# Two cross-attention layers, each followed by a top-2 mixture of experts

A Trainium2 kernel in raw Bass, and a series of changes to it. Each change is traced through the code, then its result is given.

The kernel takes 32 tiles of 128 tokens through a softmax cross-attention layer and a second attention layer, each followed by routing to two of eight experts; layer 1 adds two shared experts. Every engine has its own program, and `sweep` unrolls the first and last rounds of a loop and runs the middle as `Fori`, and `live(k)` says whether the tile that lags or leads the round by k exists. Most working buffers come in pairs chosen by `t.par`, and products that need more precision are split into high and low parts. Named semaphores, one increment per tile or group, order every hand-over; `after` skips counts of zero or less. Normalized rows are kept in `xn_sb`, scattered by Pool into expert order in DRAM, multiplied expert by expert with a weight slice chosen through `expert_reg`, and gathered back.

## The inputs

The reference program's inputs, by name, type and shape:

~~~text
x: float32 [32, 128, 128]
ctx_1024: float32 [32, 77, 128]
L0_xattn_Wq: float32 [128, 128]
L0_xattn_bq: float32 [128]
L0_xattn_Wk: float32 [128, 128]
L0_xattn_bk: float32 [128]
L0_xattn_Wv: float32 [128, 128]
L0_xattn_bv: float32 [128]
L0_xattn_Wo: float32 [128, 128]
L0_xattn_bo: float32 [128]
L0_ffn_Wg: float32 [8, 128]
L0_ffn_W1: float32 [8, 256, 128]
L0_ffn_b1: float32 [8, 256]
L0_ffn_W2: float32 [8, 256, 128]
L0_ffn_b2: float32 [8, 256]
L0_ffn_W3: float32 [8, 128, 256]
L0_ffn_b3: float32 [8, 128]
L1_xattn_Wq: float32 [128, 128]
L1_xattn_bq: float32 [128]
L1_xattn_Wk: float32 [128, 128]
L1_xattn_bk: float32 [128]
L1_xattn_Wv: float32 [128, 128]
L1_xattn_bv: float32 [128]
L1_xattn_Wp: float32 [128, 128]
L1_xattn_bp: float32 [128]
L1_ffn_rW: float32 [128, 8]
L1_ffn_rb: float32 [8]
L1_ffn_W1: float32 [8, 128, 512]
L1_ffn_b1: float32 [8, 512]
L1_ffn_W2: float32 [8, 512, 128]
L1_ffn_b2: float32 [8, 128]
L1_ffn_sW1: float32 [2, 128, 512]
L1_ffn_sb1: float32 [2, 512]
L1_ffn_sW2: float32 [2, 512, 128]
L1_ffn_sb2: float32 [2, 128]
~~~

## The kernel

This version passes the check below. Parts that the changes do not touch are left out, as marked.

~~~python
import numpy as np
import concourse.bass as bass
from concourse import mybir
from contextlib import ExitStack
F32 = mybir.dt.float32
F32R = mybir.dt.float32r
BF16 = mybir.dt.bfloat16
F16 = mybir.dt.float16
I32 = mybir.dt.int32
ALU = mybir.AluOpType
ACT = mybir.ActivationFunctionType
AX = mybir.AxisListType
P = 128
NT = 32
NK = 77
H = 16
DH = P // H
HG = 4
NG = H // HG
E = 8
TOPK = 2
NSH = 2
NPAIR = NT * TOPK
NR = NPAIR + E
F0, F1 = 256, 512
UP = 512
# ... lines 27 to 30 left out
BC = UP + P
QUAD = 4
ZR = 4
SCALE = float(1.0 / np.sqrt(np.float32(DH)))
EPS = 1e-5
BIG = 3.0e38
K_ID = 0
K_TRI = K_ID + P
K_PAIR = K_TRI + P
K_SAME = K_PAIR + P
K_BD = K_SAME + P
K_H16 = K_BD + P
K_H4 = K_H16 + H
K_REV = K_H4 + HG
K_LT = K_REV + E
K_LE = K_LT + E * E
K_TILE = K_LE + E * E
K_N = K_TILE + NR
# ... lines 49 to 65 left out
class Tile:
    def __init__(self, j, off, step=2):
        self.n = step * j + off
        self.half = step // 2 * j + off // 2
        self.par = off % 2
        self.j, self.off, self.step = j, off, step
    def __add__(self, k):
        return Tile(self.j, self.off + k, self.step)
def sweep(eng, n, ahead, behind, body, step=2):
    first = behind + 2
    first += (1 - first) % step
    last = n - ahead
    last -= (last - first) % step
    for u in range(-ahead, first):
        body(Tile(0, u), lambda k: 0 <= u + k < n)
    with eng.Fori(first // step, last // step) as j:
        for off in range(1, step + 1):
            body(Tile(j, off, step), lambda k: True)
    for u in range(last, n + behind):
        body(Tile(0, u), lambda k: 0 <= u + k < n)
def after(eng, sem, count):
    if isinstance(count, int) and count <= 0:
        return
    eng.wait_ge(sem, count)
def apart(eng, sem):
    eng.sem_inc(sem, 1)
def build(nc, a, out):
    ctx = ExitStack()
    with ctx:
        sems = {}
        def S(name):
            if name not in sems:
                sems[name] = ctx.enter_context(nc.semaphore(name))
            return sems[name]
        def sb(name, shape, dt=F32):
            return ctx.enter_context(nc.sbuf_tensor(name, shape, dt))
# ... lines 102 to 164 left out
        def kvm(t):
            return kvm_all[:, bass.ds(t.n * (P + H), P + H)]
# ... lines 167 to 202 left out
        bank = [ctx.enter_context(nc.psum_tensor(f"bank{i}", [P, 512], F32)) for i in range(8)]
        xs_dram = nc.dram_tensor("xs_sorted", (NR * P, P), F32).ap()
        ys_dram = nc.dram_tensor("ys_sorted", (NR * P, P), F32).ap()
        block = ctx.enter_context(nc.Block())
        SWEEPS = [dict(l=0, n=NR, f=F0, shared=None, base=0),
                  dict(l=1, n=NT, f=F1, shared=0, base=NR),
                  dict(l=1, n=NR, f=F1, shared=None, base=NR + NT),
                  dict(l=1, n=NT, f=F1, shared=1, base=2 * NR + NT)]
        for s in SWEEPS:
            assert s["base"] % 2 == 0
        def by_head(ap):
            return ap.rearrange("p (h d) -> p h d", d=DH)
        def cols(s):
            return W0C if s["l"] == 0 else W1C
        @block.sync
        def _(sp):
            sp.dma_start(cst[:], a["cst"]).then_inc(S("cst_in"), 16)
# ... lines 220 to 224 left out
            def biases(l, first, names):
                for i, n in enumerate(names):
                    sp.dma_start(bias[:, first + i, :], a[n].partition_broadcast(P)).then_inc(S(f"bias_in{l}"), 16)
# ... lines 228 to 252 left out
            def feed(l, wsrc, c):
                def body(u, live):
# ... lines 255 to 257 left out
                    if live(0):
                        after(sp, S(f"w_split{l}"), u.n - 1)
                        sp.dma_start(w_st[:, u.par, 0:c], wsrc[:, bass.ds(u.n * c, c)])\
                            .then_inc(S(f"w_in{l}{u.par}"), 16)
                    if l == 0 and isinstance(u.n, int) and u.n <= 2:
                        if u.n < 0:
# ... lines 264 to 295 left out
            def store(u, live):
                sp.wait_ge(S("x_final"), u.n + 1)
                sp.dma_start(out[bass.ds(u.n, 1)].rearrange("o s d -> s (o d)"),
                             x_sb[:, bass.ds(u.n, 1), :].rearrange("p o d -> p (o d)")).then_inc(S("stored"), 16)
            sweep(sp, NT, 0, 0, store)
            sp.wait_ge(S("stored"), 16 * NT)
        @block.gpsimd
        def _(pool):
            g = nc.gpsimd
            g.memset(zeros[:], 0.0).then_inc(S("zeros_set"), 1)
            g.memset(half_neg[:], -0.5).then_inc(S("pool_const"), 1)
            for i in range(2):
                g.memset(vpart[i][:, :, 0, DH:DH + 1], 1.0).then_inc(S("pool_const"), 1)
                g.memset(vpart[i][:, :, 1:3, DH:DH + 1], 0.0).then_inc(S("pool_const"), 1)
                g.memset(qz[i][:], 0.0).then_inc(S("pool_const"), 1)
                g.memset(ctxT[i][:, NK:P], 0.0).then_inc(S("pool_const"), 1)
            pool.wait_ge(S("pool_const"), 9)
            pool.wait_ge(S("bias_in0"), 16 * 4)
            pool.wait_ge(S("cst_in"), 16)
            def split_biases(step):
                if step == 0:
                    pool.wait_ge(S("b_in"), 32)
                    g.tensor_copy(b_part[0][:], b_st).then_inc(S("b_split"), 1)
                    return
                pool.wait_ge(S("b_split"), step)
                if step == 1:
                    g.tensor_tensor(b_rest, b_st, b_part[0][:], ALU.subtract).then_inc(S("b_split"), 1)
                elif step == 2:
                    g.tensor_copy(b_part[1][:], b_rest).then_inc(S("b_split"), 1)
                else:
                    g.tensor_tensor(b_part[2][:], b_rest, b_part[1][:], ALU.subtract).then_inc(S("b_split"), 1)
            def inverse_std(tag, w, t):
                pool.wait_ge(S(f"{tag}_var"), t.n + 1)
                apart(pool, S("pool_apart"))
                g.tensor_scalar(vareps[w][t.par][:], meanv[w][t.par][:, 1:2], EPS, None, ALU.add)\
                    .then_inc(S(f"{tag}_eps"), 1)
                pool.wait_ge(S(f"{tag}_eps"), t.n + 1)
                g.tensor_tensor(rstd[w][t.par][:], vareps[w][t.par][:], half_neg[:], ALU.pow)\
                    .then_inc(S(f"{tag}_rstd"), 1)
            def split_weights(l, c, t):
                if l == 0:
                    pool.wait_ge(S(f"w_in{l}{t.par}"), 16 * (t.half + 1))
                    g.tensor_copy(w_r[:, 0, bass.ds(t.n * c, c)], w_st[:, t.par, 0:c]).then_inc(S(f"w_half{l}"), 1)
                pool.wait_ge(S(f"w_half{l}"), t.n + 1)
                g.tensor_tensor(w_r[:, 1, bass.ds(t.n * c, c)], w_st[:, t.par, 0:c],
                                w_r[:, 0, bass.ds(t.n * c, c)].bitcast(F32), ALU.subtract)\
                    .then_inc(S(f"w_split{l}"), 1)
            def residual_bias(l, b, normed, t):
                pool.wait_ge(S(normed), t.n + 1)
                xt = x_sb[:, bass.ds(t.n, 1), :].rearrange("p o d -> p (o d)")
                g.tensor_tensor(xt, xt, bias[:, b, :], ALU.add).then_inc(S(f"x_bias{l}"), 1)
            def attention0(u, live):
                if live(-2):
                    t = u + -2
                    pool.wait_ge(S("o_raw0"), t.n + 1)
                    after(pool, S("ox_done"), t.n - 1)
                    g.tensor_tensor(o[t.par][:], oraw[t.par][:], bias[:, 0, :], ALU.add).then_inc(S("o_ready0"), 1)
                if live(-3):
                    inverse_std("lne0", 1, u + -3)
                if live(1):
                    t = u + 1
                    pool.wait_ge(S("kf_ready"), t.n + 1)
                    after(pool, S("s_done"), NG * (t.n - 1))
                    g.tensor_tensor(kblk[t.par][:], kf[t.par][:].unsqueeze(1).to_broadcast([P, HG, NK]),
                                    cst[:, K_H4:K_REV].unsqueeze(2).to_broadcast([P, HG, NK]), ALU.mult)\
                        .then_inc(S("kblk_ready"), 1)
                if live(0):
                    pool.wait_ge(S("v_rest"), u.n + 1)
                    after(pool, S("pv_done"), NG * (u.n - 1))
                    apart(pool, S("pool_apart"))
                    vr = vrest[u.par][:].rearrange("k (h d) -> k h d", d=DH)
                    g.tensor_copy(vpart[u.par][:, :, 1, 0:DH], vr).then_inc(S("v_part2"), 1)
                    pool.wait_ge(S("v_part2"), u.n + 1)
                    g.tensor_tensor(vpart[u.par][:, :, 2, 0:DH], vr, vpart[u.par][:, :, 1, 0:DH], ALU.subtract)\
                        .then_inc(S("v_ready"), 1)
                if live(2):
                    inverse_std("ln0", 0, u + 2)
                if live(-1):
                    residual_bias(0, 1, "xn_ready0", u + -1)
                if live(0):
                    split_weights(0, C0, u)
                if isinstance(u.n, int) and 1 <= u.n <= 4:
                    split_biases(u.n - 1)
            sweep(pool, NT, 2, 3, attention0)
            def scatter(l):
                pool.wait_ge(S("slots"), l + 1)
                if l == 0:
                    for i in range(2):
                        g.memset(qkv[i][:, 3 * P:3 * P + 1], 1.0).then_inc(S("v_ones"), 1)
                    pool.wait_ge(S("xs_zeroed"), 16 * (NR // ZR))
                for t in range(NT):
                    for c in range(TOPK):
                        g.indirect_dma_start(xs_dram, bass.IndirectOffsetOnAxis(
                            ap=slot_i[:, TOPK * t + c:TOPK * t + c + 1], axis=0), xn_sb[:, t, :], None)\
                            .then_inc(S(f"rows{l}"), 16)
            def gather(l, t):
# ... lines 392 to 397 left out
                else:
                    g.tensor_copy(idx[t.par][:], slot_i[:, bass.ds(TOPK * t.n, TOPK)]).then_inc(S(f"ga_idx{l}"), 1)
                    pool.wait_ge(S(f"ga_idx{l}"), t.n + 1)
                    apart(pool, S("pool_apart"))
# ... lines 402 to 428 left out
        def _(act):
            s_ = nc.scalar
            act.wait_ge(S("bias_in0"), 16 * 4)
            act.wait_ge(S("pool_const"), 9)
            def copy_out(dst, src):
                return s_.activation(dst, src, ACT.Copy)
            def attention0(u, live):
                def exps(t, gr):
                    G = NG * t.n + gr
                    src = bank[2 + gr % 2][0:NK, :].rearrange("k (h q) -> k h q", h=HG)
                    act.wait_ge(S("t_done"), G + 1)
                    after(act, S("p_split"), G - NG + 1)
                    s_.activation(pT[gr], src, ACT.Exp, scale=SCALE)
                    after(act, S("pv_done"), G - NG + 1)
                    s_.activation(p_hi[gr][:], src, ACT.Exp, scale=SCALE).then_inc(S("exp_done"), 1)
                if live(-1):
                    exps(u + -1, 2)
                if live(1):
                    t = u + 1
                    act.wait_ge(S("kx_done"), t.n + 1)
                    after(act, S("qT_done"), t.n - 1)
                    copy_out(xnT[t.par][:], bank[4][:, 0:P]).then_inc(S("xnT_ready0"), 1)
                    after(act, S("kblk_ready"), t.n - 1)
                    s_.activation(kf[t.par][:], bank[4][:, P:P + NK], ACT.Identity, bias=qk_col[:, 1:2])\
                        .then_inc(S("kf_ready"), 1)
                if live(0):
                    act.wait_ge(S("v_done"), u.n + 1)
                    after(act, S("pv_done"), NG * (u.n - 1))
                    copy_out(vpart[u.par][:, :, 0, 0:DH], bank[4][0:NK, 2 * P:3 * P].rearrange("k (h d) -> k h d", d=DH))\
                        .then_inc(S("v_part1"), 1)
                if live(-1):
                    exps(u + -1, 3)
                if live(-2) or live(-4):
                    w = u + -2
                    c = slice(0 if live(-2) else P, 2 * P if live(-4) else P)
                    act.wait_ge(S("ox_done"), w.n + 1)
                    after(act, S("pl_done"), w.n - 1)
                    copy_out(oxT[w.par][:, c], bank[7][:, c]).then_inc(S("ox_ready"), 1)
                if live(0):
                    exps(u, 0)
                if live(1):
                    t = u + 1
                    act.wait_ge(S("qT_done"), t.n + 1)
                    after(act, S("s_done"), NG * (t.n - 1))
                    for gr in range(NG):
                        r = slice(32 * gr, 32 * gr + 32)
                        last = s_.activation(qz[t.par][r, gr, :], bank[4][r, 3 * P:4 * P], ACT.Identity,
                                             bias=qk_col[r, 0:1])
                    last.then_inc(S("qT_ready"), 1)
                if live(0):
                    exps(u, 1)
            sweep(act, NT, 1, 4, attention0)
            def gate_exp(l):
                act.wait_ge(S("delta"), l + 1)
                s_.activation(exd[:], delta[:], ACT.Exp).then_inc(S("exd"), 1)
            def experts(s):
                b, nf = s["base"], s["f"]
                def body(u, live):
                    if live(-1):
                        t = u + -1
                        act.wait_ge(S("hT_done"), b + t.n + 1)
                        after(act, S("down_done"), b + t.n - 1)
                        copy_out(hTh[t.par][:, 0:nf], bank[2 + t.par][:, 0:nf]).then_inc(S("hTh_ready"), 1)
                    if live(1):
                        t = u + 1
                        act.wait_ge(S("xT_done"), b + t.n + 1)
                        after(act, S("up_done"), b + t.n - 1)
                        copy_out(xh[t.par][:], bank[6][:, 0:P]).then_inc(S("xh_ready"), 1)
                    if live(0):
                        act.wait_ge(S("up_done"), b + u.n + 1)
                        if s["l"] == 0:
                            after(act, S("h_ready"), b + u.n - 1)
                            s_.activation(hs[u.par][:], bank[u.par][:, 0:F0], ACT.Silu).then_inc(S("silu_done"), 1)
                        else:
                            after(act, S("hT_done"), b + u.n - 1)
                            s_.activation(hh[u.par][:], bank[u.par][:], ACT.Gelu).then_inc(S("h_ready"), 1)
                sweep(act, s["n"], 1, 1, body)
            gate_exp(0)
            def context1(u, live):
                act.wait_ge(S("c_sub"), u.n + 1)
                after(act, S("c_soft"), u.n - 1)
                s_.activation(fexp[u.par][:, P:2 * P], fsub[u.par][:, P:2 * P], ACT.Exp).then_inc(S("c_exp"), 1)
            sweep(act, NT, 0, 0, context1)
            experts(SWEEPS[0])
            def attention1(u, live):
# ... lines 514 to 517 left out
                if live(0):
                    act.wait_ge(S("qsT_done"), u.n + 1)
                    after(act, S("num_done"), u.n - 1)
                    after(act, S("oT_ready1"), u.n - 1)
                    copy_out(qsT[u.par][:], bank[3][:, 0:P]).then_inc(S("qsT_ready"), 1)
                if live(-2):
                    t = u + -2
                    act.wait_ge(S("xeT_done1"), t.n + 1)
                    after(act, S("logit_done1"), t.n - 1)
                    copy_out(xeT[t.par], bank[7][:, 0:P]).then_inc(S("xeT_ready1"), 1)
                if live(2):
                    t = u + 2
                    act.wait_ge(S("xnT_done1"), t.n + 1)
                    after(act, S("q1_done"), t.n - 1)
                    copy_out(xnT[t.par][:], bank[0][:, 0:P]).then_inc(S("xnT_ready1"), 1)
                if live(-2):
                    t = u + -2
                    act.wait_ge(S(f"w_in1{t.par}"), 16 * (t.half + 1))
                    act.wait_ge(S("num_done"), t.n + 1)
                    copy_out(w_r[:, 0, bass.ds(t.n * C1, C1)], w_st[:, t.par, 0:C1]).then_inc(S("w_half1"), 1)
            act.wait_ge(S("down_done"), NR)
            sweep(act, NT, 2, 2, attention1)
            gate_exp(1)
            for s in SWEEPS[1:]:
                experts(s)
        @block.vector
        def _(dve):
            v = nc.vector
            dve.wait_ge(S("cst_in"), 16)
            v.tensor_copy(tri[:], cst[:, K_TRI:K_PAIR]).then_inc(S("dve_const"), 1)
            v.tensor_copy(pairm[:], cst[:, K_PAIR:K_SAME]).then_inc(S("dve_const"), 1)
            v.tensor_copy(same[:], cst[:, K_SAME:K_BD]).then_inc(S("dve_const"), 1)
            v.memset(ones_b[:], 1.0).then_inc(S("dve_const"), 1)
            v.memset(ones_3[:], 1.0).then_inc(S("dve_const"), 1)
            dve.wait_ge(S("bias_in0"), 16 * 4)
            dve.wait_ge(S("pool_const"), 9)
            def xt(t):
                return x_sb[:, bass.ds(t.n, 1), :].rearrange("p o d -> p (o d)")
            def ln_stats(tag, w, t):
                apart(dve, S("dve_apart"))
                v.bn_stats(stats[w][t.par][:], xt(t)).then_inc(S(f"{tag}_stats"), 1)
                dve.wait_ge(S(f"{tag}_stats"), t.n + 1)
                apart(dve, S("dve_apart"))
                v.bn_aggr(meanv[w][t.par][:], stats[w][t.par][:]).then_inc(S(f"{tag}_var"), 1)
            def ln_apply(tag, w, t, dst):
                dve.wait_ge(S(f"{tag}_rstd"), t.n + 1)
                return v.tensor_scalar(dst, xt(t), meanv[w][t.par][:, 0:1], rstd[w][t.par][:],
                                       ALU.subtract, ALU.mult)
            def expert_input(l, t):
                after(dve, S(f"xeT_done{l}"), t.n - 1)
                ln_apply(f"lne{l}", 1, t, xe[t.par][:]).then_inc(S(f"xe_ready{l}"), 1)
                v.tensor_scalar(xn_sb[:, bass.ds(t.n, 1), :].rearrange("p o d -> p (o d)"), xt(t),
                                meanv[1][t.par][:, 0:1], rstd[1][t.par][:], ALU.subtract, ALU.mult)\
                    .then_inc(S(f"xn_kept{l}"), 1)
            def add_projection(l, bnk, t):
                dve.wait_ge(S(f"proj_done{l}"), t.n + 1)
                dve.wait_ge(S(f"x_bias{l}"), t.n + 1)
                v.tensor_tensor(xt(t), xt(t), bnk, ALU.add).then_inc(S(f"x_added{l}"), 1)
                dve.wait_ge(S(f"x_added{l}"), t.n + 1)
            def attention0(u, live):
                def scores(gr):
                    G = NG * u.n + gr
                    sc = bank[gr % 2][:, 0:HG * NK].rearrange("q (h k) -> q h k", h=HG)
                    dve.wait_ge(S("s_done"), G + 1)
                    v.reduce_max(smax[gr % 2][:], sc, AX.X).then_inc(S("s_max"), 1)
                    dve.wait_ge(S("s_max"), G + 1)
                    after(dve, S("t_done"), G - 1)
                    v.tensor_tensor(sm[gr % 2][:], sc, smax[gr % 2][:].unsqueeze(2).to_broadcast([P, HG, NK]),
                                    ALU.subtract).then_inc(S("s_sub"), 1)
                def split(t, gr):
                    G = NG * t.n + gr
                    dve.wait_ge(S("exp_done"), G + 1)
                    after(dve, S("pv_done"), G - NG + 1)
                    v.tensor_tensor(p_lo[gr][:], pT[gr], p_hi[gr][:], ALU.subtract).then_inc(S("p_split"), 1)
                if live(-2):
                    t = u + -2
                    ov = osum[t.par]
                    dve.wait_ge(S("pv_done"), NG * (t.n + 1))
                    v.reduce_sum(ov[:], bank[5 + t.par][:, 0:3 * H * (DH + 1)]
                                 .rearrange("q (h c d) -> q h d c", h=H, c=3), AX.X).then_inc(S("o_sum"), 1)
# ... lines 598 to 600 left out
                    after(dve, S("o_ready0"), t.n - 1)
                    v.tensor_tensor(oraw[t.par][:].rearrange("q (h d) -> q h d", h=H), ov[:, :, 0:DH],
                                    rden[t.par][:].unsqueeze(2).to_broadcast([P, H, DH]), ALU.mult)\
                        .then_inc(S("o_raw0"), 1)
                if live(0):
                    scores(0)
                if live(-1):
                    split(u + -1, 1)
                if live(0):
                    dve.wait_ge(S("v_part1"), u.n + 1)
                    after(dve, S("v_ready"), u.n - 1)
                    v.tensor_tensor(vrest[u.par][:].rearrange("k (h d) -> k h d", d=DH),
                                    bank[4][0:NK, 2 * P:3 * P].rearrange("k (h d) -> k h d", d=DH),
                                    vpart[u.par][:, :, 0, 0:DH], ALU.subtract).then_inc(S("v_rest"), 1)
                if live(-3) or live(-5):
                    w = u + -3
                    dve.wait_ge(S("pl_done"), w.n + 1)
                if live(-5):
                    t = u + -5
                    lgt = lg[:, bass.ds(t.n, 1), :].rearrange("p o e -> p (o e)")
                    v.tensor_copy(lgt, bank[7][:, 3 * P:3 * P + E])\
                        .then_inc(S("lg_ready0"), 1)
                    if not live(-3):
                        dve.wait_ge(S("lg_ready0"), t.n + 1)
                if live(-3):
                    t = u + -3
                    dve.wait_ge(S("x_bias0"), t.n + 1)
                    v.tensor_tensor(xt(t), xt(t), bank[7][:, 2 * P:3 * P], ALU.add).then_inc(S("x_added0"), 1)
                    dve.wait_ge(S("x_added0"), t.n + 1)
                    ln_stats("lne0", 1, t)
                if live(0):
                    scores(1)
                if live(-1):
                    split(u + -1, 2)
                if live(2):
                    t = u + 2
                    if isinstance(t.n, int) and t.n == 0:
                        dve.wait_ge(S("x_in0"), 16)
                    if isinstance(t.n, int) and t.n == 2:
                        dve.wait_ge(S("x_in"), 16)
                    ln_stats("ln0", 0, t)
                if live(0):
                    scores(2)
                if live(-1):
                    split(u + -1, 3)
                if live(-3):
                    t = u + -3
                    after(dve, S("ox_done"), t.n + 1)
                    ln_apply("lne0", 1, t, xe[t.par][:]).then_inc(S("xe_ready0"), 1)
                    v.tensor_scalar(xn_sb[:, bass.ds(t.n, 1), :].rearrange("p o d -> p (o d)"), xt(t),
                                    meanv[1][t.par][:, 0:1], rstd[1][t.par][:], ALU.subtract, ALU.mult)\
                        .then_inc(S("xn_kept0"), 1)
                if live(0):
                    scores(3)
                    split(u, 0)
                if live(2):
                    t = u + 2
                    after(dve, S("kx_done"), t.n - 1)
                    ln_apply("ln0", 0, t, xn[t.par][:]).then_inc(S("xn_ready0"), 1)
            sweep(dve, NT, 2, 5, attention0)
            def route(l):
                count = [0]
                link_sem = S(f"route{l}")
                def link(ins):
                    count[0] += 1
                    ins.then_inc(link_sem, 1)
                    dve.wait_ge(link_sem, count[0])
                def over_e(ap):
                    return ap.unsqueeze(2).to_broadcast([P, NT, E])
                rev = cst[:, K_REV:K_LT].unsqueeze(1).to_broadcast([P, NT, E])
                dve.wait_ge(S(f"lg_ready{l}"), NT)
                src = lg
                for c in range(TOPK):
                    link(v.reduce_max(top[:, c, :], src[:], AX.X))
                    link(v.tensor_tensor(eqs[:], src[:], over_e(top[:, c, :]), ALU.is_equal))
                    link(v.tensor_tensor(eqs[:], eqs[:], rev, ALU.mult))
                    link(v.reduce_max(first[:, c, :], eqs[:], AX.X))
                    link(v.tensor_tensor(oh[:, :, c, :], rev, over_e(first[:, c, :]), ALU.is_equal))
                    if c == 0:
                        link(v.tensor_scalar(eqs[:], oh[:, :, 0, :], -BIG, None, ALU.mult))
                        link(v.tensor_tensor(lg2[:], eqs[:], lg[:], ALU.add))
                        src = lg2
                v.tensor_tensor(delta[:], top[:, 1, :], top[:, 0, :], ALU.subtract).then_inc(S("delta"), 1)
                dve.wait_ge(S("colsum"), l + 1)
                link(v.tensor_copy(csum[:], bank[7][:, 0:4].unsqueeze(2).to_broadcast([P, 4, P])))
                v.tensor_copy(ones_b[:], ones_b[:]).then_inc(S("csum"), 1)
                dve.wait_ge(S("counts"), l + 1)
                link(v.tensor_scalar(cnt[:], bank[7][:, 16:16 + E], float(P - 1), None, ALU.add))
                link(v.tensor_copy(cnt_i[:], cnt[:]))
                link(v.tensor_single_scalar(til_i[:], cnt_i[:], 7, ALU.arith_shift_right))
                link(v.tensor_copy(til[:], til_i[:]))
                tb = til[:].unsqueeze(1).to_broadcast([P, E, E])
                for i, (k, dst) in enumerate(((K_LT, t_start), (K_LE, t_end))):
                    link(v.tensor_tensor(tmp64[:, i], tb, cst[:, k:k + E * E].rearrange("p (a b) -> p a b", a=E),
                                         ALU.mult))
                    link(v.reduce_sum(dst[:], tmp64[:, i], AX.X))
                link(v.tensor_scalar(row0[:], t_start[:], float(P), None, ALU.mult))
                link(v.tensor_tensor(posn[:], bank[5][:].rearrange("p (c e) -> p c e", e=E),
                                     row0[:].unsqueeze(1).to_broadcast([P, NPAIR, E]), ALU.add))
                link(v.tensor_tensor(posn[:], posn[:], oh[:].rearrange("p t c e -> p (t c) e"), ALU.mult))
                link(v.reduce_sum(slot[:], posn[:], AX.X))
                v.tensor_copy(slot_i[:], slot[:]).then_inc(S("slots"), 1)
                link(v.tensor_tensor(ecmp[:], t_end[0:1, :].unsqueeze(1).to_broadcast([1, NR, E]),
                                     cst[0:1, K_TILE:K_TILE + NR].unsqueeze(2).to_broadcast([1, NR, E]), ALU.is_le))
                link(v.reduce_sum(eacc[:], ecmp[:], AX.X))
                link(v.tensor_scalar(eacc[:], eacc[:], float(E - 1), None, ALU.min))
                v.tensor_copy(e_i[:], eacc[:]).then_inc(S("emap"), 1)
                dve.wait_ge(S("exd"), l + 1)
                link(v.tensor_scalar(wsum[:], exd[:], 1.0, None, ALU.add))
                link(v.reciprocal(gate[:, :, 0], wsum[:]))
                link(v.tensor_tensor(gate[:, :, 1], exd[:], gate[:, :, 0], ALU.mult))
            def experts(s):
                b, nf = s["base"], s["f"]
                def body(u, live):
                    if live(-1):
                        t = u + -1
                        dve.wait_ge(S("hTh_ready"), b + t.n + 1)
                        v.tensor_tensor(hTl[t.par][:, 0:nf], bank[2 + t.par][:, 0:nf], hTh[t.par][:, 0:nf].bitcast(F32),
                                        ALU.subtract).then_inc(S("hTl_ready"), 1)
                    if live(1):
                        t = u + 1
                        dve.wait_ge(S("xh_ready"), b + t.n + 1)
                        v.tensor_tensor(xl[t.par][:], bank[6][:, 0:P], xh[t.par][:].bitcast(F32), ALU.subtract)\
                            .then_inc(S("xl_ready"), 1)
                    if live(0) and s["l"] == 0:
                        dve.wait_ge(S("silu_done"), b + u.n + 1)
                        after(dve, S("hT_done"), b + u.n - 1)
                        v.tensor_tensor(hh[u.par][:, 0:F0], hs[u.par][:], bank[u.par][:, F0:2 * F0], ALU.mult)\
                            .then_inc(S("h_ready"), 1)
                    if live(2) and s["shared"] is not None:
                        t = u + 2
                        after(dve, S("xT_done"), b + t.n - 1)
                        v.tensor_copy(xr[t.par][:], xn_sb[:, bass.ds(t.n, 1), :].rearrange("p o d -> p (o d)"))\
                            .then_inc(S("xr_copied"), 1)
                    if live(-2):
                        t = u + -2
                        dve.wait_ge(S("down_done"), b + t.n + 1)
                        bk = bank[4 + t.par]
                        if s["shared"] is not None:
                            v.scalar_tensor_tensor(xt(t), bk[:, 0:P], 1.0 / NSH, xt(t), ALU.mult, ALU.add)\
                                .then_inc(S("y_half"), 1)
                            dve.wait_ge(S("y_half"), s["shared"] * NT + t.n + 1)
                            v.scalar_tensor_tensor(xt(t), bk[:, P:2 * P], 1.0 / NSH, xt(t), ALU.mult, ALU.add)\
                                .then_inc(S("y_ready"), 1)
                        else:
                            after(dve, S(f"y_out{s['l']}{t.par}"), 16 * t.half)
                            v.reduce_sum(ysb[t.par][:], bk[:, 0:2 * P].rearrange("p (a d) -> p d a", a=2), AX.X)\
                                .then_inc(S("y_ready"), 1)
                    if s["shared"] == 1 and live(-6):
                        dve.wait_ge(S("y_ready"), b + u.n - 6 + 1)
                        combine(1, u + -6, "x_final")
                sweep(dve, s["n"], 2, 6 if s["shared"] == 1 else 2, body)
            def combine(l, t, done):
                dve.wait_ge(S(f"yg_in{l}{t.par}"), 32 * (t.half + 1))
                for c in range(TOPK):
                    v.scalar_tensor_tensor(xt(t), yg[t.par][:, c, :], gate[:, bass.ds(t.n, 1), c], xt(t),
                                           ALU.mult, ALU.add).then_inc(S(f"comb{l}" if c == 0 else done), 1)
                    dve.wait_ge(S(f"comb{l}" if c == 0 else done), t.n + 1)
            route(0)
# ... lines 760 to 770 left out
            def context1(u, live):
# ... lines 772 to 780 left out
                if live(0):
                    dve.wait_ge(S("kc_done"), u.n + 1)
                    after(dve, S("kvp_done"), u.n - 1)
                    v.tensor_tensor(qkv[u.par][:, P:3 * P], bank[u.par][:, 0:2 * P],
                                    bias[:, 3:5, :].rearrange("p i d -> p (i d)"), ALU.add).then_inc(S("c_bias"), 1)
                    dve.wait_ge(S("c_bias"), u.n + 1)
                    k = by_head(qkv[u.par][:, P:2 * P])
# ... lines 788 to 796 left out
            def attention1(u, live):
# ... lines 798 to 812 left out
                if live(-1):
                    t = u + -1
                    dve.wait_ge(S("num_done"), t.n + 1)
                    v.reciprocal(rden[t.par][:], bank[4][:, P:P + H]).then_inc(S("rden1"), 1)
                    dve.wait_ge(S("rden1"), t.n + 1)
# ... lines 818 to 824 left out
                if live(-1):
# ... lines 826 to 828 left out
                    after(dve, S("proj_done1"), t.n - 1)
                    v.tensor_tensor(oT[t.par], bank[5][:, 0:P], qsT[t.par][:], ALU.add).then_inc(S("oT_ready1"), 1)
                if live(2):
                    t = u + 2
# ... lines 833 to 838 left out
                if live(-2):
                    t = u + -2
                    dve.wait_ge(S("logit_done1"), t.n + 1)
                    v.tensor_tensor(lg[:, bass.ds(t.n, 1), :].rearrange("p o e -> p (o e)"), bank[7][:, 2 * P:2 * P + E],
                                    rb[:], ALU.add).then_inc(S("lg_ready1"), 1)
                if live(-1):
                    t = u + -1
                    add_projection(1, bank[6][:, 0:P], t)
                    ln_stats("lne1", 1, t)
            sweep(dve, NT, 3, 2, attention1)
            route(1)
            for s in SWEEPS[1:]:
                experts(s)
        @block.tensor
        def _(pe):
            mm = nc.tensor.matmul
            pe.wait_ge(S("cst_in"), 16)
            pe.wait_ge(S("wa_in0"), 16 * 5)
            pe.wait_ge(S("dve_const"), 5)
            def one(out_, l_, r_):
                return mm(out_, l_, r_, start=True, stop=True)
            def turn(out_, in_):
                return nc.tensor.transpose(out_, in_, ident)
            def attention0(u, live):
                def scores(gr):
                    G = NG * u.n + gr
                    if gr == 0:
                        pe.wait_ge(S("qT_ready"), u.n + 1)
                        pe.wait_ge(S("kblk_ready"), u.n + 1)
                    after(pe, S("s_sub"), G - 1)
                    one(bank[gr % 2][:, 0:HG * NK], qz[u.par][:, gr, :],
                        kblk[u.par][:].rearrange("p h k -> p (h k)")).then_inc(S("s_done"), 1)
                def turns(t, gr):
                    G = NG * t.n + gr
                    pe.wait_ge(S("s_sub"), G + 1)
                    after(pe, S("exp_done"), G - 1)
                    for h in range(HG):
                        last = turn(bank[2 + gr % 2][0:NK, h * P:(h + 1) * P], sm[gr % 2][:, h, :])
                    last.then_inc(S("t_done"), 1)
                def values(t, gr):
                    if gr == 0:
                        pe.wait_ge(S("v_ready"), t.n + 1)
                        after(pe, S("o_sum"), t.n - 1)
                    pe.wait_ge(S("p_split"), NG * t.n + gr + 1)
                    for h in range(HG):
                        hd = HG * gr + h
                        w = 3 * (DH + 1)
                        vp = vpart[t.par][:, hd, :, :].rearrange("k c d -> k (c d)")
                        mm(bank[5 + t.par][:, hd * w:(hd + 1) * w], p_hi[gr][:, h, :], vp, start=True, stop=False)
                        last = mm(bank[5 + t.par][:, hd * w:(hd + 1) * w], p_lo[gr][:, h, :], vp, start=False, stop=True)
                    last.then_inc(S("pv_done"), 1)
                prev = u + -1
                if live(-1):
# ... lines 892 to 898 left out
                if live(1):
                    t = u + 1
                    pe.wait_ge(S("xn_ready0"), t.n + 1)
                    pe.wait_ge(S(f"ctx_in0{t.par}"), 16 * (t.half + 1))
                    turn(bank[4][:, 0:P], xn[t.par][:])
                    one(bank[4][:, P:P + NK], wa[:, 1, :], ctxT[t.par][:, 0:NK]).then_inc(S("kx_done"), 1)
# ... lines 905 to 970 left out
            def experts(s):
                b, nf, wc = s["base"], s["f"], cols(s)
                nb = nf // P
                def expert(t):
                    if s["shared"] is not None:
                        return E + s["shared"]
                    return pe.snap(expert_reg[t.off % QUAD], min_val=0, max_val=E - 1)
                def body(u, live):
                    if live(-1):
                        t = u + -1
                        pe.wait_ge(S("h_ready"), b + t.n + 1)
                        after(pe, S("hTl_ready"), b + t.n - 1)
                        for c in range(nb):
                            last = turn(bank[2 + t.par][:, c * P:(c + 1) * P], hh[t.par][:, c * P:(c + 1) * P])
                        last.then_inc(S("hT_done"), 1)
                    if live(1):
                        t = u + 1
                        if s["shared"] is not None:
                            pe.wait_ge(S("xr_copied"), s["shared"] * NT + t.n + 1)
                        else:
                            pe.wait_ge(S(f"xr_in{s['l']}{t.par}"), 16 * (t.half + 1))
                        after(pe, S("xl_ready"), b + t.n)
                        turn(bank[6][:, 0:P], xr[t.par][:]).then_inc(S("xT_done"), 1)
                    if live(0):
                        ex = expert(u)
                        pe.wait_ge(S("xl_ready"), b + u.n + 1)
                        after(pe, S("h_ready"), b + u.n - 1)
                        wu = bass.ds(ex * wc, UP)
                        bk = bank[u.par][:]
                        mm(bk, ones_3[:], b_row[:, bass.ds(ex * BC, UP)], start=True, stop=False)
                        mm(bk, xh[u.par][:], w_r[:, 0, wu], start=False, stop=False)
                        mm(bk, xl[u.par][:], w_r[:, 0, wu], start=False, stop=False)
                        mm(bk, xh[u.par][:], w_r[:, 1, wu], start=False, stop=True).then_inc(S("up_done"), 1)
                    if live(1) and s["shared"] is None:
                        pe.reg_load(expert_reg[(u.off + 1) % QUAD], e_i[0:1, bass.ds((u + 1).n, 1)])
                    if live(-2):
                        t = u + -2
                        ex = expert(t)
                        pe.wait_ge(S("hTl_ready"), b + t.n + 1)
                        after(pe, S("y_ready"), b + t.n - 1)
                        bk = bank[4 + t.par][:, 0:2 * P]
                        for c in range(nb):
                            wd = w_r[:, :, bass.ds(ex * wc + UP + c * P, P)]
                            mm(bk, hTh[t.par][:, c * P:(c + 1) * P], wd, start=(c == 0), stop=False)
                            mm(bk, hTl[t.par][:, c * P:(c + 1) * P], wd, start=False, stop=False)
                        last = mm(bk[:, 0:P], ones_3[:], b_row[:, bass.ds(ex * BC + UP, P)], start=False, stop=True)
                        last.then_inc(S("down_done"), 1)
                sweep(pe, s["n"], 1, 2, body, QUAD)
            def context1(u, live):
                if live(1):
                    t = u + 1
                    pe.wait_ge(S(f"ctx_in1{t.par}"), 16 * (t.half + 1))
                    after(pe, S("c_bias"), t.n - 1)
                    one(bank[t.par][:, 0:2 * P], ctxT[t.par][:], wa[:, 5:7, :].rearrange("p i d -> p (i d)"))\
                        .then_inc(S("kc_done"), 1)
                if live(-1):
                    t = u + -1
                    pe.wait_ge(S("c_soft"), t.n + 1)
                    after(pe, S("kvm_ready"), 2 * (t.n - 1))
                    one(bank[2 + t.par][:, 0:P + 1], fsm[t.par][0:NK, P:2 * P], qkv[t.par][0:NK, 2 * P:3 * P + 1])\
                        .then_inc(S("kvp_done"), 1)
# ... lines 1032 to 1040 left out
            def attention1(u, live):
# ... lines 1042 to 1046 left out
                if live(-1):
                    t = u + -1
                    pe.wait_ge(S("qsT_ready"), t.n + 1)
                    after(pe, S("o_raw1"), t.n)
                    one(bank[4][:, 0:P + H], qsT[t.par][:], kvm(t)).then_inc(S("num_done"), 1)
                if live(0):
                    pe.wait_ge(S("f_soft"), u.n + 1)
# ... lines 1054 to 1060 left out
                if live(-2):
                    t = u + -2
                    pe.wait_ge(S("xe_ready1"), t.n + 1)
                    after(pe, S("lg_ready1"), t.n)
                    turn(bank[7][:, 0:P], xe[t.par][:]).then_inc(S("xeT_done1"), 1)
                if live(2):
                    t = u + 2
# ... lines 1068 to 1086 left out
def kernel(**inputs):
# ... lines 1088 to 1091 left out
    def rows_first(w):
        return np.moveaxis(w, -2, 0)
    def halves(w):
        e, f, d = w.shape
        return w.reshape(e, f // P, P, d).transpose(2, 0, 1, 3).reshape(P, e, f // P * d)
# ... lines 1097 to 1114 left out
    aps = {k[3:]: nc.dram_tensor(k, v.shape, mybir.dt.from_np(v.dtype), kind="ExternalInput").ap()
           for k, v in arrays.items()}
    out = nc.dram_tensor("out", (NT, P, P), F32, kind="ExternalOutput").ap()
# ... lines 1118 to 1121 left out
~~~

## The check

Each version is built for the chip and then run in the instruction-level simulator with its race detector on. The run must end, and the outputs must be finite and agree with the reference within bounds. A version can fail by a data race (a PSUM bank conflict among them), a semaphore race, a deadlock, NaN or inf, wrong values, a read of memory that it has not written, or a refusal by the build. The simulator fills memory that was never written with NaN and refuses most reads of bytes that still belong to an earlier tile.

## Change 1, to the kernel above

~~~diff
--- before.py
+++ after.py
@@ -379,6 +379,7 @@
             sweep(pool, NT, 2, 3, attention0)
             def scatter(l):
                 pool.wait_ge(S("slots"), l + 1)
+                pool.wait_ge(S(f"xn_kept{l}"), NT)
                 if l == 0:
                     for i in range(2):
                         g.memset(qkv[i][:, 3 * P:3 * P + 1], 1.0).then_inc(S("v_ones"), 1)
@@ -432,6 +433,10 @@
             act.wait_ge(S("pool_const"), 9)
             def copy_out(dst, src):
                 return s_.activation(dst, src, ACT.Copy)
+            def keep_expert_input(l, t):
+                act.wait_ge(S(f"xe_ready{l}"), t.n + 1)
+                copy_out(xn_sb[:, bass.ds(t.n, 1), :].rearrange("p o d -> p (o d)"), xe[t.par][:])\
+                    .then_inc(S(f"xn_kept{l}"), 1)
             def attention0(u, live):
                 def exps(t, gr):
                     G = NG * t.n + gr
@@ -477,6 +482,8 @@
                     last.then_inc(S("qT_ready"), 1)
                 if live(0):
                     exps(u, 1)
+                if live(-4):
+                    keep_expert_input(0, u + -4)
             sweep(act, NT, 1, 4, attention0)
             def gate_exp(l):
                 act.wait_ge(S("delta"), l + 1)
@@ -525,6 +532,7 @@
                     act.wait_ge(S("xeT_done1"), t.n + 1)
                     after(act, S("logit_done1"), t.n - 1)
                     copy_out(xeT[t.par], bank[7][:, 0:P]).then_inc(S("xeT_ready1"), 1)
+                    keep_expert_input(1, t)
                 if live(2):
                     t = u + 2
                     act.wait_ge(S("xnT_done1"), t.n + 1)
@@ -565,10 +573,8 @@
                                        ALU.subtract, ALU.mult)
             def expert_input(l, t):
                 after(dve, S(f"xeT_done{l}"), t.n - 1)
+                after(dve, S(f"xn_kept{l}"), t.n - 1)
                 ln_apply(f"lne{l}", 1, t, xe[t.par][:]).then_inc(S(f"xe_ready{l}"), 1)
-                v.tensor_scalar(xn_sb[:, bass.ds(t.n, 1), :].rearrange("p o d -> p (o d)"), xt(t),
-                                meanv[1][t.par][:, 0:1], rstd[1][t.par][:], ALU.subtract, ALU.mult)\
-                    .then_inc(S(f"xn_kept{l}"), 1)
             def add_projection(l, bnk, t):
                 dve.wait_ge(S(f"proj_done{l}"), t.n + 1)
                 dve.wait_ge(S(f"x_bias{l}"), t.n + 1)
@@ -646,10 +652,8 @@
                 if live(-3):
                     t = u + -3
                     after(dve, S("ox_done"), t.n + 1)
+                    after(dve, S("xn_kept0"), t.n - 1)
                     ln_apply("lne0", 1, t, xe[t.par][:]).then_inc(S("xe_ready0"), 1)
-                    v.tensor_scalar(xn_sb[:, bass.ds(t.n, 1), :].rearrange("p o d -> p (o d)"), xt(t),
-                                    meanv[1][t.par][:, 0:1], rstd[1][t.par][:], ALU.subtract, ALU.mult)\
-                        .then_inc(S("xn_kept0"), 1)
                 if live(0):
                     scores(3)
                     split(u, 0)
@@ -847,6 +851,7 @@
                     ln_stats("lne1", 1, t)
             sweep(dve, NT, 3, 2, attention1)
             route(1)
+            dve.wait_ge(S("xn_kept1"), NT)
             for s in SWEEPS[1:]:
                 experts(s)
         @block.tensor
@@ -1001,8 +1006,6 @@
                         mm(bk, xh[u.par][:], w_r[:, 0, wu], start=False, stop=False)
                         mm(bk, xl[u.par][:], w_r[:, 0, wu], start=False, stop=False)
                         mm(bk, xh[u.par][:], w_r[:, 1, wu], start=False, stop=True).then_inc(S("up_done"), 1)
-                    if live(1) and s["shared"] is None:
-                        pe.reg_load(expert_reg[(u.off + 1) % QUAD], e_i[0:1, bass.ds((u + 1).n, 1)])
                     if live(-2):
                         t = u + -2
                         ex = expert(t)
@@ -1015,6 +1018,8 @@
                             mm(bk, hTl[t.par][:, c * P:(c + 1) * P], wd, start=False, stop=False)
                         last = mm(bk[:, 0:P], ones_3[:], b_row[:, bass.ds(ex * BC + UP, P)], start=False, stop=True)
                         last.then_inc(S("down_done"), 1)
+                    if live(1) and s["shared"] is None:
+                        pe.reg_load(expert_reg[(u.off + 1) % QUAD], e_i[0:1, bass.ds((u + 1).n, 1)])
                 sweep(pe, s["n"], 1, 2, body, QUAD)
             def context1(u, live):
                 if live(1):
~~~

The change has the scalar engine fill `xn_sb` by copying `xe` in `keep_expert_input`, adds waits on `xn_kept0` and `xn_kept1`, and issues the `expert_reg` load after the down matmuls. Two things are to be checked: whether each `xe` buffer and `xn_sb` block is ordered by semaphores between all its writers and readers, and whether each `expert_reg` slot holds its tile's expert whenever `expert` snaps it.

The two `xe` buffers go by `t.par`. In layer 0, `keep_expert_input(0, u + -4)` waits for `xe_ready0`, copies, and increments `xn_kept0`; the vector engine reuses the buffer of tile t - 2 behind `after(dve, S("xn_kept0"), t.n - 1)` and `ox_done`. That copy sits in scalar round t + 2 and needs vector rounds up to t + 2 (`xe_ready0` from t + 1, scores from t + 2), while the new `xe` write is in vector round t + 3, so no circle closes. In layer 1, `xe_ready1` precedes both reads, and `xeT_done1` and `xn_kept1` precede reuse. Each layer makes 32 copies, and `scatter(l)` and the last vector sweeps wait for `NT` = 32. `act.wait_ge(S("down_done"), NR)` keeps layer-1 copies behind the layer-0 expert tiles.

The tensor sweep steps by `QUAD` = 4, so `t.off % QUAD` is the tile number modulo 4. Round u snaps slots u and u - 2 and loads u + 1, three different residues, so the load may follow the down matmuls. Tile u + 1 is snapped in rounds u + 1 and u + 3; its slot is reloaded in round u + 4.

Verdict: it passes the check.

Result: the version passed the check.

## Change 2, to the kernel above

~~~diff
--- before.py
+++ after.py
@@ -210,6 +210,12 @@
                   dict(l=1, n=NT, f=F1, shared=1, base=2 * NR + NT)]
         for s in SWEEPS:
             assert s["base"] % 2 == 0
+        def split_count(t, gr):
+            return S(f"p_split{gr % 2}"), NG // 2 * t.n + gr // 2 + 1
+        def split_exps(eng, ops, t, gr):
+            eng.wait_ge(S("exp_done"), NG * t.n + gr + 1)
+            after(eng, S("pv_done"), NG * (t.n - 1) + gr + 1)
+            ops.tensor_tensor(p_lo[gr][:], pT[gr], p_hi[gr][:], ALU.subtract).then_inc(S(f"p_split{gr % 2}"), 1)
         def by_head(ap):
             return ap.rearrange("p (h d) -> p h d", d=DH)
         def cols(s):
@@ -333,9 +339,6 @@
                 g.tensor_tensor(rstd[w][t.par][:], vareps[w][t.par][:], half_neg[:], ALU.pow)\
                     .then_inc(S(f"{tag}_rstd"), 1)
             def split_weights(l, c, t):
-                if l == 0:
-                    pool.wait_ge(S(f"w_in{l}{t.par}"), 16 * (t.half + 1))
-                    g.tensor_copy(w_r[:, 0, bass.ds(t.n * c, c)], w_st[:, t.par, 0:c]).then_inc(S(f"w_half{l}"), 1)
                 pool.wait_ge(S(f"w_half{l}"), t.n + 1)
                 g.tensor_tensor(w_r[:, 1, bass.ds(t.n * c, c)], w_st[:, t.par, 0:c],
                                 w_r[:, 0, bass.ds(t.n * c, c)].bitcast(F32), ALU.subtract)\
@@ -345,6 +348,8 @@
                 xt = x_sb[:, bass.ds(t.n, 1), :].rearrange("p o d -> p (o d)")
                 g.tensor_tensor(xt, xt, bias[:, b, :], ALU.add).then_inc(S(f"x_bias{l}"), 1)
             def attention0(u, live):
+                if live(-1):
+                    split_exps(pool, g, u + -1, 1)
                 if live(-2):
                     t = u + -2
                     pool.wait_ge(S("o_raw0"), t.n + 1)
@@ -359,6 +364,8 @@
                     g.tensor_tensor(kblk[t.par][:], kf[t.par][:].unsqueeze(1).to_broadcast([P, HG, NK]),
                                     cst[:, K_H4:K_REV].unsqueeze(2).to_broadcast([P, HG, NK]), ALU.mult)\
                         .then_inc(S("kblk_ready"), 1)
+                if live(-1):
+                    split_exps(pool, g, u + -1, 3)
                 if live(0):
                     pool.wait_ge(S("v_rest"), u.n + 1)
                     after(pool, S("pv_done"), NG * (u.n - 1))
@@ -372,8 +379,8 @@
                     inverse_std("ln0", 0, u + 2)
                 if live(-1):
                     residual_bias(0, 1, "xn_ready0", u + -1)
-                if live(0):
-                    split_weights(0, C0, u)
+                if live(-2):
+                    split_weights(0, C0, u + -2)
                 if isinstance(u.n, int) and 1 <= u.n <= 4:
                     split_biases(u.n - 1)
             sweep(pool, NT, 2, 3, attention0)
@@ -432,12 +439,15 @@
             act.wait_ge(S("pool_const"), 9)
             def copy_out(dst, src):
                 return s_.activation(dst, src, ACT.Copy)
+            def weights_hi(l, c, t):
+                act.wait_ge(S(f"w_in{l}{t.par}"), 16 * (t.half + 1))
+                copy_out(w_r[:, 0, bass.ds(t.n * c, c)], w_st[:, t.par, 0:c]).then_inc(S(f"w_half{l}"), 1)
             def attention0(u, live):
                 def exps(t, gr):
                     G = NG * t.n + gr
                     src = bank[2 + gr % 2][0:NK, :].rearrange("k (h q) -> k h q", h=HG)
                     act.wait_ge(S("t_done"), G + 1)
-                    after(act, S("p_split"), G - NG + 1)
+                    after(act, *split_count(t + -1, gr))
                     s_.activation(pT[gr], src, ACT.Exp, scale=SCALE)
                     after(act, S("pv_done"), G - NG + 1)
                     s_.activation(p_hi[gr][:], src, ACT.Exp, scale=SCALE).then_inc(S("exp_done"), 1)
@@ -477,6 +487,8 @@
                     last.then_inc(S("qT_ready"), 1)
                 if live(0):
                     exps(u, 1)
+                if live(-1):
+                    weights_hi(0, C0, u + -1)
             sweep(act, NT, 1, 4, attention0)
             def gate_exp(l):
                 act.wait_ge(S("delta"), l + 1)
@@ -604,8 +616,6 @@
                         .then_inc(S("o_raw0"), 1)
                 if live(0):
                     scores(0)
-                if live(-1):
-                    split(u + -1, 1)
                 if live(0):
                     dve.wait_ge(S("v_part1"), u.n + 1)
                     after(dve, S("v_ready"), u.n - 1)
@@ -631,7 +641,7 @@
                 if live(0):
                     scores(1)
                 if live(-1):
-                    split(u + -1, 2)
+                    split_exps(dve, v, u + -1, 2)
                 if live(2):
                     t = u + 2
                     if isinstance(t.n, int) and t.n == 0:
@@ -641,8 +651,6 @@
                     ln_stats("ln0", 0, t)
                 if live(0):
                     scores(2)
-                if live(-1):
-                    split(u + -1, 3)
                 if live(-3):
                     t = u + -3
                     after(dve, S("ox_done"), t.n + 1)
@@ -652,7 +660,7 @@
                         .then_inc(S("xn_kept0"), 1)
                 if live(0):
                     scores(3)
-                    split(u, 0)
+                    split_exps(dve, v, u, 0)
                 if live(2):
                     t = u + 2
                     after(dve, S("kx_done"), t.n - 1)
@@ -879,7 +887,7 @@
                     if gr == 0:
                         pe.wait_ge(S("v_ready"), t.n + 1)
                         after(pe, S("o_sum"), t.n - 1)
-                    pe.wait_ge(S("p_split"), NG * t.n + gr + 1)
+                    pe.wait_ge(*split_count(t, gr))
                     for h in range(HG):
                         hd = HG * gr + h
                         w = 3 * (DH + 1)
~~~

The change shares the `p_lo` subtractions between the vector and Pool engines under `p_split0` and `p_split1`, and moves the layer-0 `w_r` high-half copy to the scalar engine. Two things are to be checked: whether `split_count` gives the count each semaphore has when that group's `p_lo` is complete, and whether the shifted `weights_hi` and `split_weights` keep `w_st` reuse ordered without a cycle of waits.

`NG` is 4, so `split_count` returns 2t + 1 for groups 0 and 1 and 2t + 2 for groups 2 and 3. On `p_split0` the vector engine issues (u - 1, 2) and then (u, 0) in each round, giving the sequence (0,0), (0,2), (1,0), (1,2). On `p_split1` Pool issues (u - 1, 1) and then (u - 1, 3). Each semaphore has one incrementing engine, and its nth increment is the group that the formula numbers n. The tensor engine waits for it before reading `p_lo[gr]`; the scalar engine waits for tile t - 1's count before rewriting `pT[gr]`, and at tile 0 that count is -1 or 0 and is skipped.

The scalar engine copies the weights of tile t in its round t + 1, Pool subtracts them in its round t + 2 after `w_half0` reaches t + 1, and the load of tile t waits for `w_split0` to reach t - 1. That count covers both readers of the `w_st` half being refilled. Followed backwards, scalar round t + 1 needs Pool round t, which needs the weight copy of scalar round t - 1. The indices only fall, so no circle closes.

Verdict: it passes the check.

Result: the version passed the check.

## Change 3, on top of change 1

~~~diff
--- before.py
+++ after.py
@@ -379,7 +379,6 @@
             sweep(pool, NT, 2, 3, attention0)
             def scatter(l):
                 pool.wait_ge(S("slots"), l + 1)
-                pool.wait_ge(S(f"xn_kept{l}"), NT)
                 if l == 0:
                     for i in range(2):
                         g.memset(qkv[i][:, 3 * P:3 * P + 1], 1.0).then_inc(S("v_ones"), 1)
~~~

The change removes from `scatter` the wait for `xn_kept0` or `xn_kept1` to reach `NT`, leaving the wait on `slots`. Two things are to be checked: whether `slots` reaching 1 implies that every `keep_expert_input(0, t)` copy into `xn_sb` has completed before `scatter(0)` reads it, and whether `slots` reaching 2 implies the same for layer 1 and `scatter(1)`.

`route(0)` increments `slots` after waits on `lg_ready0`, `colsum` and `counts`; its wait on `exd`, which the scalar engine increments behind all of `attention0`, comes after `slots`. The logits of tile 31 take their scalar-engine input from `oxT`. In scalar round u = 35, `copy_out(oxT[w.par][:, c], bank[7][:, c])` is issued first, and `keep_expert_input(0, u + -4)`, the copy of tile 31, after it. The Trainium skill (PSUM) calls the ScalarE queue strict FIFO, so the `oxT` copy vouches for the `xn_sb` copies of tiles 0 to 30, which are ahead of it, and not for the one behind it. The vector engine's own waits on `xn_kept0` end at 31 - 1 = 30.

So `slots` = 1 can be seen while the copy into block 31 is still open, and `scatter(0)` reads `xn_sb[:, 31, :]` by indirect DMA with no semaphore between the two. Only elapsed time separates them.

In `attention1`, `copy_out(xeT[t.par], bank[7][:, 0:P])` likewise precedes `keep_expert_input(1, t)`, so the layer-1 logits do not vouch for that copy either; `scatter(0)` is reached first and is a data race.

Verdict: it fails with a data race.

Result: the version failed with a data race.

~~~text
RaceCondition: Single-core race (core 0)
READ(xn_sb) without proper synchronization with prior op WRITE(xn_sb) which is Activation instruction #546, but this READ is only synchronized with Activation instructions through #545. The current op is SDMA packets on SWDGE queue 0 (qPoolDynamic) engines 0,1,2,3,4,5,6,7,8,9,10,11,12,13,14,15 (#62 on engine 0).
Prior Instruction I-2257 : ACT Activation wait:S[xe_ready0]>=32 out=[dt.float32@xn_sb_set+3968:[[4096, 128], [1, 128]]] in=[dt.float32@xe1_set:[[128, 128], [1, 128]], 0, 1, 0] func=ActivationFunctionType.Copy  update:S[xn_kept0]++1
[cut]
~~~

## Change 4, on top of change 1

~~~diff
--- before.py
+++ after.py
@@ -532,7 +532,6 @@
                     act.wait_ge(S("xeT_done1"), t.n + 1)
                     after(act, S("logit_done1"), t.n - 1)
                     copy_out(xeT[t.par], bank[7][:, 0:P]).then_inc(S("xeT_ready1"), 1)
-                    keep_expert_input(1, t)
                 if live(2):
                     t = u + 2
                     act.wait_ge(S("xnT_done1"), t.n + 1)
@@ -558,7 +557,7 @@
             v.memset(ones_b[:], 1.0).then_inc(S("dve_const"), 1)
             v.memset(ones_3[:], 1.0).then_inc(S("dve_const"), 1)
             dve.wait_ge(S("bias_in0"), 16 * 4)
-            dve.wait_ge(S("pool_const"), 9)
+            dve.wait_ge(S("pool_const"), 8)
             def xt(t):
                 return x_sb[:, bass.ds(t.n, 1), :].rearrange("p o d -> p (o d)")
             def ln_stats(tag, w, t):
@@ -567,14 +566,20 @@
                 dve.wait_ge(S(f"{tag}_stats"), t.n + 1)
                 apart(dve, S("dve_apart"))
                 v.bn_aggr(meanv[w][t.par][:], stats[w][t.par][:]).then_inc(S(f"{tag}_var"), 1)
+            def inverse_std(tag, w, t):
+                dve.wait_ge(S(f"{tag}_var"), t.n + 1)
+                v.tensor_scalar(rstd[w][t.par][:], meanv[w][t.par][:, 1:2], EPS, -0.5, ALU.add, ALU.pow)\
+                    .then_inc(S(f"{tag}_rstd"), 1)
             def ln_apply(tag, w, t, dst):
                 dve.wait_ge(S(f"{tag}_rstd"), t.n + 1)
                 return v.tensor_scalar(dst, xt(t), meanv[w][t.par][:, 0:1], rstd[w][t.par][:],
                                        ALU.subtract, ALU.mult)
             def expert_input(l, t):
                 after(dve, S(f"xeT_done{l}"), t.n - 1)
-                after(dve, S(f"xn_kept{l}"), t.n - 1)
                 ln_apply(f"lne{l}", 1, t, xe[t.par][:]).then_inc(S(f"xe_ready{l}"), 1)
+                v.tensor_scalar(xn_sb[:, bass.ds(t.n, 1), :].rearrange("p o d -> p (o d)"), xt(t),
+                                meanv[1][t.par][:, 0:1], rstd[1][t.par][:], ALU.subtract, ALU.mult)\
+                    .then_inc(S(f"xn_kept{l}"), 1)
             def add_projection(l, bnk, t):
                 dve.wait_ge(S(f"proj_done{l}"), t.n + 1)
                 dve.wait_ge(S(f"x_bias{l}"), t.n + 1)
~~~

The change returns the layer-1 `xn_sb` write to the vector engine's `expert_input`, lowers that engine's `pool_const` wait to 8, and defines an `inverse_std` there. Two things are to be checked: whether every Pool memset the vector engine depends on is complete before its use, and whether the new `xn_sb` writes are ordered against all other accesses and bring `xn_kept1` to every awaited count.

Pool increments `pool_const` nine times: once for `half_neg`, then four memsets for each of two buffers, ending with `ctxT[1][:, NK:P]`. Each Q7 core works in strict FIFO, so 8 leaves only that last memset open. The vector engine's printed use of these buffers is `vpart[u.par][:, :, 0, 0:DH]`, columns the scalar engine fills and `v_part1` announces. `qz` is filled by the scalar engine and `half_neg` is read by Pool, and both engines still wait for 9. The tensor engine reads the padded columns of `ctxT` in `context1`, after `qT_ready` increments that the scalar engine gives behind its wait for 9. The new `inverse_std` is a definition; `lne1_rstd` still comes from Pool.

In `expert_input` the vector engine writes block t of `xn_sb` and increments `xn_kept1`, once per tile, 32 in all, which `scatter(1)` and the wait after `route(1)` require. The layer-0 scalar copies precede `exd`, awaited in `route(0)`. Layer-1 attention needs `num_done`, hence `qsT_ready`, which the scalar engine gives after `act.wait_ge(S("down_done"), NR)`, when the expert tiles have consumed the rows of `scatter(0)`. With the scalar reader of `xe` gone from layer 1, `xeT_done1` alone guards reuse of that buffer.

Verdict: it passes the check.

Result: the version passed the check.

## Change 5, on top of change 1

~~~diff
--- before.py
+++ after.py
@@ -851,7 +851,6 @@
                     ln_stats("lne1", 1, t)
             sweep(dve, NT, 3, 2, attention1)
             route(1)
-            dve.wait_ge(S("xn_kept1"), NT)
             for s in SWEEPS[1:]:
                 experts(s)
         @block.tensor
~~~

The change removes the vector engine's wait for `xn_kept1` to reach `NT` between `route(1)` and the last expert sweeps. Two things are to be checked: whether the `exd` wait in `route(1)` orders every `keep_expert_input(1, t)` copy before the `xr` copies read `xn_sb`, and whether the scalar engine issues `gate_exp(1)` after all those copies, so that its `exd` increment implies their completion.

`route(1)` ends with `dve.wait_ge(S("exd"), l + 1)`, a count of 2, followed by the gate arithmetic. The `xr` copies that read `xn_sb` are issued on the same vector queue in `experts(s)` for `SWEEPS[1:]`, after `route(1)`. `gate_exp(0)` gives the first increment of `exd` and `gate_exp(1)` the second, so passing the wait means that the activation of `gate_exp(1)` has completed.

On the scalar engine `sweep(act, NT, 2, 2, attention1)` runs u from -2 to 33, and `keep_expert_input(1, t)` with t = u - 2 makes its 32 copies there. `gate_exp(1)` is the next statement after that sweep. The Trainium skill (PSUM) gives ScalarE a strict FIFO queue and has an engine-attached increment fire on completion of its instruction, so `exd` = 2 stands behind every copy.

The deleted wait for 32 increments of `xn_kept1` therefore added nothing to what the vector engine already knew. `scatter(1)`, on Pool, keeps its own `pool.wait_ge(S(f"xn_kept{l}"), NT)`, and `expert_input` keeps its wait for reuse of `xe`.

Verdict: it passes the check.

Result: the version passed the check.
